# A change to a kernel

A Trainium2 kernel in raw Bass. Each change is traced through the code before it is run; then its result is given, and at the end why.

## The inputs

From the reference program:

~~~python
kernel_name = 'mk_seq_postln_d2_jaxref_r8_98fd07'
~~~

The reference program's inputs, by name, type and shape:

~~~text
L0_attn_hidden_states: float32 [1, 1024, 512]
L0_attn_w_q_down: float32 [512, 192]
L0_attn_w_q_up_nope: float32 [192, 4096]
L0_attn_w_q_up_rope: float32 [192, 2048]
L0_attn_w_kv_down: float32 [512, 64]
L0_attn_w_k_rope: float32 [512, 64]
L0_attn_w_uk: float32 [4096, 64]
L0_attn_w_uv: float32 [4096, 64]
L0_attn_w_out: float32 [4096, 512]
L0_ffn_W: float32 [512, 512]
L0_ffn_b: float32 [512]
L0_ffn_A: float32 [64, 512]
L0_ffn_B: float32 [512, 64]
L0_ffn_gate_w: float32 [4, 512]
L0_ffn_gate_b: float32 [4]
L1_attn_w_qkv: float32 [1536, 512]
L1_attn_q_ln_w: float32 [512]
L1_attn_q_ln_b: float32 [512]
L1_attn_k_ln_w: float32 [512]
L1_attn_k_ln_b: float32 [512]
L1_attn_w_out: float32 [512, 512]
L1_ffn_ln_w: float32 [512]
L1_ffn_gate_w: float32 [1792, 512]
L1_ffn_up_w: float32 [1792, 512]
L1_ffn_down_w: float32 [512, 1792]
~~~

## The kernel

This version passes the check below. Parts that the changes do not touch are left out, as marked.

~~~python
from contextlib import ExitStack
import numpy as np
import concourse.bass as bass
from concourse import mybir
F32 = mybir.dt.float32
F32R = mybir.dt.float32r
BF16 = mybir.dt.bfloat16
ACT = mybir.ActivationFunctionType
ALU = mybir.AluOpType
AX = mybir.AxisListType
P = 128
S = 1024
D = 512
ST = S // P
DK = D // P
BANK = 512
# ... lines 17 to 28 left out
class Alloc:
    def __init__(self, nc, ctx):
        self.nc, self.ctx = nc, ctx
    def sb(self, name, shape, dt=F32):
        return self.ctx.enter_context(self.nc.sbuf_tensor(name, shape, dt))
    def ps(self, name, shape, dt=F32):
        return self.ctx.enter_context(self.nc.psum_tensor(name, shape, dt))
    def sem(self, name):
        return self.ctx.enter_context(self.nc.semaphore(name))
# ... lines 38 to 42 left out
        last = pe.matmul(out, l, r, start=start and n == 0, stop=stop and n == len(terms) - 1)
    return last
def stage_latent(nc, io, keep):
    with ExitStack() as ctx:
        al = Alloc(nc, ctx)
# ... lines 48 to 55 left out
        tr = [al.ps(f"tr{i}", [P, DK, P]) for i in range(2)]
        pj = [al.ps(f"pj{i}", [P, BANK]) for i in range(4)]
        pc = al.ps("pc", [P, ST, KVL])
        x_in, wd_in = [al.sem(f"a_x_in{n}") for n in range(2)], al.sem("a_wd_in")
# ... lines 60 to 63 left out
        ckv_ps, done = al.sem("a_ckv_ps"), al.sem("a_done")
# ... lines 65 to 175 left out
def stage_mla(nc, io, keep):
    with ExitStack() as ctx:
        al = Alloc(nc, ctx)
# ... lines 179 to 189 left out
        probs = [al.sb(f"probs{i}", [P, S]) for i in range(4)]
# ... lines 191 to 194 left out
        sc = [al.ps(f"sc{i}", [P, S]) for i in range(2)]
# ... lines 196 to 209 left out
        def load_q(sp, r):
# ... lines 211 to 213 left out
            for w, r0, r1 in ((wa_f, 0, P), (wb_f, P, QL)):
                src = cols("w_q_up_rope", 2 * DR, 2 * DR, r0, r1)
# ... lines 216 to 221 left out
        def load_o(sp, r):
            rows = lambda w: io[w][bass.ds(r * 2 * DV, 2 * DV), :].rearrange("(e d) n -> d e n", e=2)
# ... lines 224 to 228 left out
        with nc.Block() as block:
# ... lines 230 to 247 left out
            def _(pe):
# ... lines 249 to 279 left out
                def score(p, n):
# ... lines 281 to 286 left out
                    rows = slice(i * P, (i + 1) * P)
                    width = (i + 1) * P
                    for c0 in range(0, width, BANK):
                        w = min(BANK, width - c0)
                        keys = slice(c0, c0 + w)
                        diagonal = c0 + w == width
# ... lines 293 to 308 left out
                def values(p, g):
                    pe.wait_ge(pt_ev, NG * p + (8 if g == 0 else NG))
                    if g == 1:
                        pe.wait_ge(acc, 8 * p + 3)
                    for j in range(4 * (g + 1)):
                        off = max(0, j - 4 * g) * P
                        for e in range(2):
                            last = pe.matmul(mb[0][64 * e:64 * e + 64, off:BANK], keep.ckv[:, j, :],
                                             pt[g][:, e, j, off:BANK], start=(j == 0), stop=(j == 4 * g + 3))
                    last.then_inc(pv, 1)
# ... lines 319 to 325 left out
                def out_tile(p, j, more):
# ... lines 327 to 339 left out
                    rows = slice(j * P, (j + 1) * P)
# ... lines 341 to 373 left out
            def _(act):
# ... lines 375 to 396 left out
                def turned(p, n):
                    i, e = n // 2, n % 2
                    for g, (m, j0, nb) in enumerate(groups):
                        if m == n:
                            act.wait_ge(pt_ps, NG * p + g + 1)
                            act.copy(pt[i // 4][:, e, j0:j0 + nb, (i % 4) * P:(i % 4 + 1) * P],
                                     tb[g % 2][:, 0:nb, :]).then_inc(pt_ev, 1)
# ... lines 404 to 436 left out
            def _(dve):
# ... lines 438 to 447 left out
                def rope_queries(r):
                    rope = slice(64, 128)
                    for n in range(6):
# ... lines 451 to 453 left out
                        if n < 4:
                            dve.scalar_tensor_tensor(out=q_f[n // 2][rope, half], in0=bank[rope, :], scalar=SCALE0,
                                                     in1=keep.cos[rope, half], op0=ALU.mult, op1=ALU.mult).then_inc(qdve, 1)
                        else:
                            for e in range(2):
                                rows = slice(64 * e, 64 * e + 64)
# ... lines 460 to 463 left out
                def row_max(p, n):
                    dve.wait_ge(scores, NS * p + n + 1)
                    dve.tensor_reduce(stat[:, 0, n % 4:n % 4 + 1], sc[n % 2][:, 0:(n // 2 + 1) * P], AX.X, ALU.max,
                                      negate=True).then_inc(negmax, 1)
                def normalise(p, n):
                    s, w = n % 4, (n // 2 + 1) * P
                    dve.wait_ge(exped, NS * p + n + 1)
                    dve.reciprocal(stat[:, 2, s:s + 1], stat[:, 1, s:s + 1]).then_inc(recip, 1)
                    dve.wait_ge(recip, NS * p + n + 1)
                    dve.tensor_scalar(probs[s][:, 0:w], probs[s][:, 0:w], stat[:, 2, s:s + 1], None,
                                      ALU.mult).then_inc(pnorm, 1)
                def latent_out(p, g):
                    dve.wait_ge(olat_h, 2 * p + g + 1)
                    half = slice(g * BANK, (g + 1) * BANK)
                    dve.tensor_tensor(ol_l[:, half], mb[0][:], ol_h[:, half].bitcast(F32), ALU.subtract).then_inc(olat_l, 1)
# ... lines 479 to 482 left out
                def pair(p, more):
# ... lines 484 to 495 left out
                    dve.tensor_tensor(wo_l[:], mb[1][:], wo_h[:].bitcast(F32), ALU.subtract).then_inc(wol_ok, 1)
# ... lines 497 to 508 left out
            def _(pool):
                def queries(r):
# ... lines 511 to 517 left out
                    for e in range(2):
                        pool.wait_ge(qh_ok, 2 * r + e + 1)
                        pool.tensor_tensor(q_l[e][:], q_f[e][:], q_h[e][:].bitcast(F32), ALU.subtract).then_inc(ql_ok, 1)
# ... lines 521 to 523 left out
class Norm:
    def __init__(self, al, name, n):
# ... lines 526 to 528 left out
        self.st_ok, self.mv_ok, self.ve_ok, self.sd_ok, self.rs_ok, self.x_ok = (
            al.sem(f"{name}_{s}") for s in ("st", "mv", "ve", "sd", "rs", "x"))
# ... lines 531 to 544 left out
    def apply(self, dve, t, x):
        dve.tensor_scalar(x, x, self.mv[:, t, 0:1], self.rs[:, t:t + 1], ALU.subtract, ALU.mult).then_inc(self.x_ok, 1)
RANKS = (8, 16, 32, 64)
MR = RANKS[-1]
NR = len(RANKS)
CLIP = 8.0
HD1 = 16
SCALE1 = HD1 ** -0.5
def stage_route(nc, io, keep):
    with ExitStack() as ctx:
        al = Alloc(nc, ctx)
# ... lines 556 to 564 left out
        tr = [al.ps(f"c_tr{i}", [P, DK, P]) for i in range(2)]
# ... lines 566 to 569 left out
        w_in, b_in, tr_ps, tr_h, tr_l, ag_ps, ag_ev, route, biased, out_ps, out_ev = (
            al.sem("c_" + n) for n in names.split())
# ... lines 572 to 579 left out
        def shape(n):
            src, dst, cols = jobs[n]
            return src[0].shape[0], src[0].shape[1]
        with nc.Block() as block:
            @block.sync
            def _(sp):
                sp.dma_start(w_f[:], io["L0_ffn_W"].rearrange("(t p) n -> p t n", p=P)).then_inc(w_in, 16)
                sp.dma_start(ag_f[0:MR, :], io["L0_ffn_A"]).then_inc(w_in, 16)
                sp.dma_start(ag_f[MR:MR + NR, :], io["L0_ffn_gate_w"]).then_inc(w_in, 16)
                sp.dma_start(b_f[:], io["L0_ffn_B"].rearrange("(t p) n -> p t n", p=P)).then_inc(w_in, 16)
                sp.dma_start(bias[:], io["L0_ffn_b"].partition_broadcast(P)).then_inc(b_in, 16)
                sp.dma_start(gate_b[:], io["L0_ffn_gate_b"].partition_broadcast(P)).then_inc(b_in, 16)
                sp.dma_start(keep.wqkv[:], io["L1_attn_w_qkv"].rearrange("(t p) n -> p t n", p=P)).then_inc(keep.wqkv_in, 16)
                for n, name in enumerate(("q_ln_w", "q_ln_b", "k_ln_w", "k_ln_b")):
                    sp.dma_start(keep.qk_ln[:, n, :], io["L1_attn_" + name].partition_broadcast(P)).then_inc(keep.ln_in, 16)
            @block.tensor
            def _(pe):
                def turn(n):
                    rows, cols = shape(n)
# ... lines 599 to 645 left out
            def _(act):
                def split(n):
                    rows, cols = shape(n)
                    act.wait_ge(tr_ps, n + 1)
                    dst = jobs[n][1][0]
                    act.copy(dst[:, :, jobs[n][2]], tr[n % 2][0:cols, :, 0:rows]).then_inc(tr_h, 1)
# ... lines 652 to 656 left out
                for n in range(2):
                    act.wait_ge(ag_ps, n + 1)
                    act.copy(ag[:, 4 * n:4 * n + 4, :], pag[n][:]).then_inc(ag_ev, 1)
# ... lines 660 to 663 left out
            def _(dve):
                def split(n):
                    rows, cols = shape(n)
                    dst_h, dst_l = jobs[n][1]
                    dve.wait_ge(tr_h, n + 1)
                    dve.tensor_tensor(dst_l[:, :, jobs[n][2]], tr[n % 2][0:cols, :, 0:rows],
                                      dst_h[:, :, jobs[n][2]].bitcast(F32), ALU.subtract).then_inc(tr_l, 1)
# ... lines 671 to 673 left out
                for n in range(JX):
                    split(n)
                n1.inverse(dve)
                for j in range(ST):
                    n1.apply(dve, j, keep.x[:, j, :])
                    if j >= 1:
                        split(JX + j - 1)
                split(JL - 1)
                scores = ag[:, :, MR:MR + NR]
# ... lines 683 to 688 left out
                dve.tensor_reduce(top[:], scores, AX.X, ALU.max).then_inc(route, 1)
                dve.wait_ge(route, 2)
                dve.tensor_tensor(less[:], scores, top[:].unsqueeze(2).to_broadcast([P, ST, NR]), ALU.is_lt).then_inc(route, 1)
                dve.wait_ge(route, 3)
                for r in range(1, NR - 1):
                    dve.tensor_tensor(less[:, :, r], less[:, :, r], less[:, :, r - 1], ALU.mult).then_inc(route, 1)
                    dve.wait_ge(route, 3 + r)
                for r in range(1, NR):
                    c0, c1 = RANKS[r - 1], RANKS[r]
                    dve.tensor_tensor(ag[:, :, c0:c1], ag[:, :, c0:c1],
                                      less[:, :, r - 1:r].to_broadcast([P, ST, c1 - c0]), ALU.mult).then_inc(route, 1)
                for n in range(JL, JL + 2):
                    split(n)
# ... lines 702 to 717 left out
def stage_qkv(nc, io, keep):
    with ExitStack() as ctx:
        al = Alloc(nc, ctx)
        xT_h, xT_l = al.sb("x2T_h", [P, DK, S], F32R), al.sb("x2T_l", [P, DK, S], F32R)
        NW = 3 * D // P
        wT_h, wT_l = al.sb("wqkvT_h", [P, DK, 3 * D], F32R), al.sb("wqkvT_l", [P, DK, 3 * D], F32R)
        tr = [al.ps(f"d_tr{i}", [P, DK, P]) for i in range(2)]
        po = [al.ps(f"d_po{i}", [P, D]) for i in range(4)]
        nq = Norm(al, "nqk", 2 * ST)
        names = "tr_ps tr_h tr_l out_ps clip scaled_q scaled_k done"
        tr_ps, tr_h, tr_l, out_ps, clip, scaled_q, scaled_k, done = (al.sem("d_" + n) for n in names.split())
        jobs = [([keep.x[:, j, k * P:(k + 1) * P] for k in range(DK)], xT_h, xT_l, slice(j * P, (j + 1) * P)) for j in range(ST)]
        jobs += [([keep.wqkv[:, t, k * P:(k + 1) * P] for k in range(DK)], wT_h, wT_l, slice(t * P, (t + 1) * P)) for t in range(NW)]
        order = [(j, c) for c in range(2) for j in range(ST)] + [(j, 2) for j in range(ST)]
        dest = (keep.q, keep.k, keep.v)
        with nc.Block() as block:
            @block.tensor
            def _(pe):
                pe.wait_ge(keep.wqkv_in, 16)
                for n, (src, h, l, cols) in enumerate(jobs):
                    if n >= 2:
                        pe.wait_ge(tr_l, n - 1)
                    for k in range(DK):
                        last = pe.transpose(tr[n % 2][:, k, :], src[k], keep.ident[:])
                    last.then_inc(tr_ps, 1)
                for n, (j, c) in enumerate(order):
# ... lines 744 to 747 left out
                    rows, cols = slice(j * P, (j + 1) * P), slice(c * D, (c + 1) * D)
                    terms = []
                    for k in range(DK):
                        terms += [(xT_h[:, k, rows], wT_h[:, k, cols]), (xT_l[:, k, rows], wT_h[:, k, cols]),
                                  (xT_h[:, k, rows], wT_l[:, k, cols])]
                    three(pe, po[n % 4][:], terms).then_inc(out_ps, 1)
            @block.scalar
            def _(act):
                for n, (src, h, l, cols) in enumerate(jobs):
                    act.wait_ge(tr_ps, n + 1)
                    act.copy(h[:, :, cols], tr[n % 2][:]).then_inc(tr_h, 1)
                nq.root(act)
            @block.vector
            def _(dve):
                for n, (src, h, l, cols) in enumerate(jobs):
                    dve.wait_ge(tr_h, n + 1)
                    dve.tensor_tensor(l[:, :, cols], tr[n % 2][:], h[:, :, cols].bitcast(F32), ALU.subtract).then_inc(tr_l, 1)
                for n, (j, c) in enumerate(order):
                    dve.wait_ge(out_ps, n + 1)
                    dve.tensor_scalar(dest[c][:, j, :], po[n % 4][:], CLIP, -CLIP, ALU.min, ALU.max).then_inc(clip, 1)
                    if c < 2:
                        dve.wait_ge(clip, n + 1)
                        nq.stats(dve, n, dest[c][:, j, :])
                    if n == 2 * ST:
                        nq.variance(dve)
                nq.inverse(dve)
                dve.wait_ge(keep.ln_in, 64)
                for t in list(range(ST, 2 * ST)) + list(range(ST)):
                    nq.apply(dve, t, dest[t // ST][:, t % ST, :])
                for j in range(ST):
                    dve.wait_ge(nq.x_ok, ST + j + 1)
                    dve.scalar_tensor_tensor(out=keep.q[:, j, :], in0=keep.q[:, j, :], scalar=SCALE1,
                                             in1=keep.qk_ln[:, 0, :], op0=ALU.mult, op1=ALU.mult).then_inc(scaled_q, 1)
                for j in range(ST):
                    dve.wait_ge(scaled_q, j + 1)
                    dve.scalar_tensor_tensor(out=keep.q[:, j, :], in0=keep.qk_ln[:, 1, :], scalar=SCALE1,
                                             in1=keep.q[:, j, :], op0=ALU.mult, op1=ALU.add).then_inc(done, 1)
            @block.gpsimd
            def _(pool):
                pool.wait_ge(keep.ln_in, 64)
                for j in range(ST):
                    pool.wait_ge(nq.x_ok, j + 1)
                    pool.tensor_tensor(keep.k[:, j, :], keep.k[:, j, :], keep.qk_ln[:, 2, :], ALU.mult).then_inc(scaled_k, 1)
                for j in range(ST):
                    pool.wait_ge(scaled_k, j + 1)
                    pool.tensor_tensor(keep.k[:, j, :], keep.k[:, j, :], keep.qk_ln[:, 3, :], ALU.add).then_inc(done, 1)
H1 = 32
HG = 4
GROUPS = H1 // HG
EX = 16
def alibi_columns():
    m = np.arange(1, H1 + 1, dtype=np.float32) * np.float32(8.0 / H1)
    slope = np.float32(1.0) / np.power(np.float32(2.0), m)
    bits = slope.view(np.uint32)
    slope_h = ((bits + np.uint32(0x800)) & np.uint32(0xFFFFF000)).view(np.float32)
    slope_l = slope - slope_h
    q, k = (np.zeros((GROUPS, P, ST, HG, EX), np.float32) for _ in range(2))
    pos = (np.arange(ST)[None, :] * P + np.arange(P)[:, None]).astype(np.float32)[None, :, :, None]
    sh, sl = (x.reshape(GROUPS, 1, 1, HG) for x in (slope_h, slope_l))
    k[..., 0] = k[..., 1] = 1.0
# ... lines 808 to 995 stand in the diff
    with ExitStack() as ctx:
        al = Alloc(nc, ctx)
        xT_h, xT_l = al.sb("x3T_h", [P, DK, S], F32R), al.sb("x3T_l", [P, DK, S], F32R)
        RING = 3
        gT, uT, dT = (al.sb(n, [P, IT, D]) for n in ("gT", "uT", "dT"))
        lnw = al.sb("lnw", [P, D])
        ms, m2 = al.sb("ms", [P, ST]), al.sb("m2", [P, ST])
        n3, n4 = Norm(al, "n3", ST), Norm(al, "n4", ST)
        nr = Norm(al, "nr", ST)
        names = "wo_in ln_in w_in tr_ps tr_h tr_l wt_ps wt_act wt_dve out_ps out_ev nx ms"
        wo_in, ln_in, w_in, tr_ps, tr_h, tr_l, wt_ps, wt_act, wt_dve, out_ps, out_ev, nx, ms_ok = (
            al.sem("g_" + n) for n in names.split())
        w_ins = [al.sem(f"g_w_in{i}") for i in range(RING)]
        tr_src = keep.attn
        with ExitStack() as c1:
            a1 = Alloc(nc, c1)
            wo_f = a1.sb("wo_f", [P, DK, D])
            woT_h, woT_l = a1.sb("woT_h", [P, DK, D], F32R), a1.sb("woT_l", [P, DK, D], F32R)
            stage = a1.sb("w_stage", [P, RING, 3, D])
            tr = [a1.ps(f"g_tr{i}", [P, DK, P]) for i in range(4)]
            po = [a1.ps(f"g_po{i}", [P, D]) for i in range(4)]
            jobs = [([wo_f[:, t, k * P:(k + 1) * P] for k in range(DK)], woT_h, woT_l, slice(t * P, (t + 1) * P)) for t in range(DK)]
            jobs += [([keep.attn[:, j, k * P:(k + 1) * P] for k in range(DK)], xT_h, xT_l, slice(j * P, (j + 1) * P)) for j in range(ST)]
            JX = len(jobs)
            jobs += [([keep.attn[:, j, k * P:(k + 1) * P] for k in range(DK)], xT_h, xT_l, slice(j * P, (j + 1) * P)) for j in range(ST)]
            wjobs = [(t, c) for t in range(IT) for c in range(3)]
            with nc.Block() as block:
                @block.sync
                def _(sp):
                    sp.dma_start(wo_f[:], io["L1_attn_w_out"].rearrange("(t p) n -> p t n", p=P)).then_inc(wo_in, 16)
                    sp.dma_start(lnw[:], io["L1_ffn_ln_w"].partition_broadcast(P)).then_inc(ln_in, 16)
                    for t in range(IT):
                        if t >= RING:
                            sp.wait_ge(wt_ps, 3 * (t - RING) + 3)
                        r = slice(t * P, (t + 1) * P)
                        sp.dma_start(stage[:, t % RING, 0, :], io["L1_ffn_gate_w"][r, :]).then_inc(w_ins[t % RING], 16)
                        sp.dma_start(stage[:, t % RING, 1, :], io["L1_ffn_up_w"][r, :]).then_inc(w_ins[t % RING], 16)
                        sp.dma_start(stage[:, t % RING, 2, :].rearrange("p (k c) -> p k c", k=DK),
                                     io["L1_ffn_down_w"][:, r].rearrange("(k p) c -> p k c", p=P)).then_inc(w_ins[t % RING], 16)
                @block.tensor
                def _(pe):
                    def turn(n):
                        if n >= 2:
                            pe.wait_ge(tr_l, n - 1)
                        for k, src in enumerate(jobs[n][0]):
                            last = pe.transpose(tr[n % 2][:, k, :], src, keep.ident[:])
                        last.then_inc(tr_ps, 1)
                    def turn_weight(m):
                        t, c = wjobs[m]
                        if c == 0:
                            pe.wait_ge(w_ins[t % RING], 48 * (t // RING + 1))
                        if m >= 2:
                            pe.wait_ge((wt_act, wt_dve)[m % 2], m // 2)
                        for k in range(DK):
                            last = pe.transpose(tr[2 + m % 2][:, k, :], stage[:, t % RING, c, k * P:(k + 1) * P], keep.ident[:])
# ... lines 1051 to 1054 left out
                    for j in range(ST):
# ... lines 1056 to 1058 left out
                        rows = slice(j * P, (j + 1) * P)
                        terms = []
                        for k in range(DK):
                            terms += [(xT_h[:, k, rows], woT_h[:, k, :]), (xT_l[:, k, rows], woT_h[:, k, :]),
                                      (xT_h[:, k, rows], woT_l[:, k, :])]
# ... lines 1064 to 1070 left out
                def _(act):
                    def split(n):
                        act.wait_ge(tr_ps, n + 1)
                        act.copy(jobs[n][1][:, :, jobs[n][3]], tr[n % 2][:]).then_inc(tr_h, 1)
                    for n in range(JX):
                        split(n)
                    for m in range(0, len(wjobs), 2):
                        t, c = wjobs[m]
                        act.wait_ge(wt_ps, m + 1)
                        act.copy((gT, uT, dT)[c][:, t, :], tr[2][:].rearrange("p k c -> p (k c)")).then_inc(wt_act, 1)
# ... lines 1081 to 1083 left out
                    for n in range(JX, len(jobs)):
                        split(n)
                @block.vector
                def _(dve):
                    def split(n):
                        dve.wait_ge(tr_h, n + 1)
                        h, l, cols = jobs[n][1:]
                        dve.tensor_tensor(l[:, :, cols], tr[n % 2][:], h[:, :, cols].bitcast(F32), ALU.subtract).then_inc(tr_l, 1)
                    for n in range(JX):
                        split(n)
# ... lines 1094 to 1099 left out
                    def weight(m):
                        t, c = wjobs[m]
                        dve.wait_ge(wt_ps, m + 1)
                        dve.tensor_copy((gT, uT, dT)[c][:, t, :], tr[3][:].rearrange("p k c -> p (k c)")).then_inc(wt_dve, 1)
# ... lines 1104 to 1112 left out
                    dve.tensor_tensor(m2[:], nr.mv[:, :, 0], nr.mv[:, :, 0], ALU.mult).then_inc(ms_ok, 1)
# ... lines 1114 to 1120 left out
                    for j in range(ST):
                        dve.scalar_tensor_tensor(out=keep.attn[:, j, :], in0=keep.x[:, j, :], scalar=nr.rs[:, j:j + 1],
                                                 in1=lnw[:], op0=ALU.mult, op1=ALU.mult).then_inc(nx, 1)
                    for n in range(JX, len(jobs)):
                        split(n)
# ... lines 1126 to 1128 left out
        wh, wl, gu, ex_ok, den_ok, rec_ok, sil_ok, af_ok, ah_ok, al_ok, down, fin = (al.sem("h_" + n) for n in names.split())
        w_h = [[al.sb(f"{n}_h{i}", [P, D], F32R) for n in "gud"] for i in range(2)]
        w_l = [[al.sb(f"{n}_l{i}", [P, D], F32R) for n in "gud"] for i in range(2)]
        ex, den = al.sb("ex", [P, BANK]), al.sb("den", [P, BANK])
        act_f = al.sb("act_f", [P, BANK])
        a_h = [al.sb(f"a_h{i}", [P, BANK], F32R) for i in range(2)]
        a_l = [al.sb(f"a_l{i}", [P, BANK], F32R) for i in range(2)]
# ... lines 1136 to 1138 left out
        with nc.Block() as block:
# ... lines 1140 to 1149 left out
            def _(pe):
                def down_part(n, u, first, last):
                    pe.wait_ge(ah_ok, n + 1)
                    pe.wait_ge(al_ok, n + 1)
                    for j in range(4):
                        rows = slice(j * P, (j + 1) * P)
# ... lines 1156 to 1158 left out
                def make(half):
                    def step(base, n, t, u):
                        first, cols = isinstance(t, int) and t == 0, slice(half * BANK, (half + 1) * BANK)
# ... lines 1162 to 1165 left out
                        for c, dst in ((0, pg[u]), (1, pu[u])):
# ... lines 1167 to 1171 left out
                            three(pe, dst[:], terms).then_inc(gu, 1)
# ... lines 1173 to 1182 left out
            def _(act):
                def step(base, n, t, u):
                    if not (isinstance(n, int) and n < 2):
                        act.wait_ge(down, n - 1)
                    for c, w in enumerate((gT, uT, dT)):
                        src = w[:, t, :] if isinstance(t, int) else w[:, bass.ds(t, 1), :].rearrange("p o c -> p (o c)")
                        act.copy(w_h[u][c][:], src).then_inc(wh, 1)
# ... lines 1190 to 1192 left out
                    act.activation(ex[:], pg[u][:], ACT.Exp, scale=-1.0).then_inc(ex_ok, 1)
                    act.wait_ge(af_ok, n + 1)
                    act.copy(a_h[u][:], act_f[:]).then_inc(ah_ok, 1)
# ... lines 1196 to 1199 left out
            def _(pool):
                def step(base, n, t, u):
                    if not (isinstance(n, int) and n < 2):
                        pool.wait_ge(down, n - 1)
                    for c, w in enumerate((gT, uT, dT)):
                        src = w[:, t, :] if isinstance(t, int) else w[:, bass.ds(t, 1), :].rearrange("p o c -> p (o c)")
                        pool.wait_ge(wh, 3 * n + c + 1)
                        pool.tensor_tensor(w_l[u][c][:], src, w_h[u][c][:].bitcast(F32), ALU.subtract).then_inc(wl, 1)
# ... lines 1208 to 1210 left out
            def _(dve):
                def step(base, n, t, u):
# ... lines 1213 to 1218 left out
                    dve.tensor_tensor(act_f[:], pg[u][:], den[:], ALU.mult).then_inc(sil_ok, 1)
                    dve.wait_ge(sil_ok, n + 1)
                    dve.tensor_tensor(act_f[:], pu[u][:], act_f[:], ALU.mult).then_inc(af_ok, 1)
                    dve.wait_ge(ah_ok, n + 1)
                    dve.tensor_tensor(a_l[u][:], act_f[:], a_h[u][:].bitcast(F32), ALU.subtract).then_inc(al_ok, 1)
# ... lines 1224 to 1237 left out
def program(nc, io, out, upto=9):
    with ExitStack() as ctx:
        al = Alloc(nc, ctx)
        keep = Kept()
        keep.x = al.sb("x_tok", [P, ST, D])
        keep.ident, keep.ident_b = al.sb("ident", [P, P]), al.sb("ident_b", [P, P], BF16)
        keep.mask, keep.mask_t = al.sb("mask", [P, P], BF16), al.sb("mask_t", [P, P], BF16)
# ... lines 1245 to 1254 left out
        with ExitStack() as layer1:
            a1 = Alloc(nc, layer1)
            keep.attn = a1.sb("attn", [P, ST, D])
            with ExitStack() as heads:
                a2 = Alloc(nc, heads)
                keep.q, keep.k, keep.v = (a2.sb("l1_" + n, [P, ST, D]) for n in "qkv")
                with ExitStack() as proj:
                    a3 = Alloc(nc, proj)
                    keep.wqkv, keep.qk_ln = a3.sb("wqkv", [P, 3 * D // P, D]), a3.sb("qk_ln", [P, 4, D])
                    keep.wqkv_in, keep.ln_in = a3.sem("wqkv_in"), a3.sem("ln_in")
# ... lines 1265 to 1272 left out
        with ExitStack() as last:
            stored = Alloc(nc, last).sem("stored")
# ... lines 1275 to 1291 left out
def kernel(**inputs):
# ... lines 1293 to 1296 left out
    io = {n: nc.dram_tensor(f"in_{n}", a.shape, mybir.dt.from_np(a.dtype), kind="ExternalInput").ap()
# ... lines 1298 to 1302 left out
~~~

## The check

Each version is built for the chip and then run in the instruction-level simulator with its race detector on. The run must end, and the outputs must be finite and agree with the reference within bounds. A version can fail by a data race, a semaphore race, a deadlock, NaN or inf, wrong values, a read of memory that it has not written, or a refusal by the build. The simulator fills memory that was never written with NaN and refuses most reads of bytes that still belong to an earlier tile.

## Change 1, to the kernel above

~~~diff
--- before.py
+++ after.py
@@ -808,188 +808,284 @@
     q[..., 2], q[..., 3], q[..., 4], q[..., 5] = sh, sl, -pos, -pos
     k[..., 2], k[..., 3], k[..., 4], k[..., 5] = pos, pos, sh, sl
     return q, k
+CHUNKS = [(j, half) for half in range(2) for j in range(4 * (half + 1))]
+M_STEPS = HG * ST
+E_STEPS = HG * len(CHUNKS)
+def m_step(n):
+    return n % HG, ST - 1 - n // HG
+def chunk_cols(c):
+    j, half = CHUNKS[c]
+    first = max(j * P, half * BANK)
+    return first, (half + 1) * BANK - first
+def alibi_order(with_m):
+    order, m, m_cols, e_cols = [], 0, -3 * S, 0
+    for c in range(len(CHUNKS)):
+        for h in range(HG):
+            while with_m and m < M_STEPS and m_cols <= e_cols:
+                order.append(("m", m))
+                m_cols += (m_step(m)[1] + 1) * P
+                m += 1
+            order.append(("e", HG * c + h))
+            e_cols += chunk_cols(c)[1]
+        if c >= 1:
+            order.append(("pv", c - 1))
+        if c == 7:
+            order.append(("back", 0))
+    order += [("m", n) for n in range(m, M_STEPS if with_m else 0)]
+    return order + [("pv", len(CHUNKS) - 1)]
 def stage_alibi(nc, io, keep):
     with ExitStack() as ctx:
         al = Alloc(nc, ctx)
         qx, kx = al.sb("qx", [P, ST, HG, 64], F32R), al.sb("kx", [P, ST, HG, 64], F32R)
-        qT, kT = al.sb("qT", [P, 2, S], F32R), al.sb("kT", [P, 2, S], F32R)
-        vx = al.sb("vx", [P, ST, HG, 32])
-        probs = [al.sb(f"l1_probs{i}", [P, HG, S]) for i in range(2)]
+        qT, kT = ([al.sb(f"{n}T{u}", [P, 2, S], F32R) for u in range(2)] for n in "qk")
+        vx = [al.sb(f"vx{u}", [P, ST, HG, 32]) for u in range(2)]
+        RING = 3
+        probs = [al.sb(f"l1_probs{i}", [P, HG, BANK]) for i in range(RING)]
         nmax, nmax_h = al.sb("nmax", [P, HG, ST]), al.sb("nmax_h", [P, HG, ST], F32R)
-        nmax_hl = al.sb("nmax_hl", [P, HG, ST, 2])
-        oT = al.sb("oT", [P, S])
-        rsum = al.sb("rsum", [P, ST, HG])
-        sc = [al.ps(f"l1_sc{i}", [P, S]) for i in range(2)]
-        pv, pm = al.ps("l1_pv", [P, S]), al.ps("l1_pm", [P, S])
-        names = ("x_in ones qx_ok kx_ok vx_ok t_ps qT_ok kT_ok scores maxed split mT_ps mT_ok sE exped pv_ps oT_ok "
-                 "back recip done")
-        (x_in, ones, qx_ok, kx_ok, vx_ok, t_ps, qT_ok, kT_ok, scores, maxed, split, mT_ps, mT_ok, sE, exped, pv_ps, oT_ok,
-         back, recip, done) = (al.sem("e_" + n) for n in names.split())
-        STEPS = HG * ST
-        def cols(w, g):
-            return w[:, :, bass.ds(g * (HG * HD1), HG * HD1)].rearrange("p j (h c) -> p j h c", h=HG)
+        nmax_hl = al.sb("nmax_hl", [P, HG, 2, ST])
+        mT = al.sb("mT", [HG * 2 * ST, P], F32R)
+        oT = [al.sb(f"oT{half}", [P, BANK]) for half in range(2)]
+        rsum = al.sb("rsum", [P, 4, HG])
+        sm = [al.ps(f"l1_sm{i}", [P, S]) for i in range(2)]
+        se = [al.ps(f"l1_se{i}", [P, BANK]) for i in range(2)]
+        pv, tr = al.ps("l1_pv", [P, BANK]), al.ps("l1_tr", [P, BANK])
+        names = ("x_in ones built vx_ok t_ps qT_ok kT_ok scores maxed nmaxh split rows_ps rows_in sE exped pv_ps oT_ok "
+                 "back recip tr_free")
+        (x_in, ones, built, vx_ok, t_ps, qT_ok, kT_ok, scores, maxed, nmaxh_ok, split, rows_ps, rows_in, sE, exped, pv_ps,
+         oT_ok, back_ps, recip, tr_free) = (al.sem("e_" + n) for n in names.split())
+        NC, LAST = len(CHUNKS), GROUPS - 1
+        BUILT = 6
+        ROWS = 16 * 2 * HG
+        first_half = 4
+        def cols(w, g, j=slice(None)):
+            return w[:, j, bass.ds(g * (HG * HD1), HG * HD1)].rearrange("p j (h c) -> p j h c", h=HG)
         def rows(h):
             return slice(64 * (h % 2), 64 * (h % 2) + 64), h // 2
+        def phases(eng, phase):
+            with eng.Fori(0, (GROUPS - 2) // 2) as i:
+                for u in range(2):
+                    phase(i * 2 + u, u, True, True)
+            phase(LAST - 1, 0, True, False)
+            phase(LAST, 1, False, False)
         with nc.Block() as block:
             @block.sync
             def _(sp):
                 def load(g):
                     for dst, src in ((qx, "alibi_q"), (kx, "alibi_k")):
-                        sp.dma_start(dst[:, :, :, 0:EX].bitcast(F32), io[src][bass.ds(g, 1)].squeeze(0) if 0 else
-                                     io[src][g]).then_inc(x_in, 16)
+                        sp.dma_start(dst[:, :, :, 0:EX].bitcast(F32), io[src][g]).then_inc(x_in, 16)
+                def maxima(g, u, first=False):
+                    sp.wait_ge(tr_free, 1 if first else 3 * g)
+                    for h in range(HG):
+                        for c in range(2):
+                            src = (2 * h + c) * ST
+                            sp.dma_start(qT[u][64 * (h % 2) + c:64 * (h % 2) + c + 1, h // 2, :].bitcast(F32),
+                                         mT[src:src + ST, :].bitcast(F32)).then_inc(rows_in, 16)
+                def phase(g, u, more):
+                    maxima(g + 1, 1 - u)
+                    if more:
+                        sp.wait_ge(t_ps, 4 * g + 12)
+                        load(g + 3)
                 load(0)
-                with sp.Fori(1, GROUPS) as g:
-                    sp.wait_ge(t_ps, 4 * g)
-                    load(g)
+                sp.wait_ge(t_ps, 4)
+                load(1)
+                maxima(0, 0, first=True)
+                sp.wait_ge(t_ps, 8)
+                load(2)
+                with sp.Fori(0, 2) as i:
+                    for u in range(2):
+                        phase(i * 2 + u, u, True)
+                for g in range(4, LAST):
+                    phase(g, g % 2, g + 3 <= LAST)
             @block.tensor
             def _(pe):
-                def group(g):
+                def build(g, u):
                     pe.wait_ge(x_in, 32 * g + 32)
-                    for n, (src, ok) in enumerate(((qx, qx_ok), (kx, kx_ok))):
-                        pe.wait_ge(ok, 3 * g + 3)
-                        for b in range(2):
-                            if n == 1:
-                                pe.wait_ge(qT_ok, 2 * g + b + 1)
+                    pe.wait_ge(built, BUILT * g + BUILT)
+                    for b in range(2):
+                        for slot, (src, free) in enumerate(((kx, kT_ok), (qx, qT_ok))):
+                            if b == 1:
+                                pe.wait_ge(free, 2 * g + 1)
                             for j in range(ST):
-                                last = pe.transpose(sc[b][:, j * P:(j + 1) * P],
+                                last = pe.transpose(sm[slot][:, j * P:(j + 1) * P],
                                                     src[:, j, 2 * b:2 * b + 2, :].rearrange("p h c -> p (h c)").bitcast(F32),
                                                     keep.ident[:])
                             last.then_inc(t_ps, 1)
-                    def maxima(h):
-                        pe.wait_ge(split, HG * g + h + 1)
-                        if h >= 1:
-                            pe.wait_ge(mT_ok, HG * g + h)
-                        for i in range(ST):
-                            last = pe.transpose(pm[0:2, i * P:(i + 1) * P], nmax_hl[:, h, i, :], keep.ident[:])
-                        last.then_inc(mT_ps, 1)
-                    for n in range(STEPS):
-                        h, i = n // ST, n % ST
-                        r, b = rows(h)
-                        if n < 2:
-                            pe.wait_ge(kT_ok, 2 * g + 2)
-                            pe.wait_ge(qT_ok, 2 * g + 2)
+                def m(g, u, n):
+                    h, i = m_step(n)
+                    r, b = rows(h)
+                    if n < 2:
+                        pe.wait_ge(kT_ok, 2 * g + 2)
+                        pe.wait_ge(qT_ok, 2 * g + 2)
+                    else:
+                        pe.wait_ge(maxed, M_STEPS * g + n - 1)
+                    width = (i + 1) * P
+                    for c0 in range(0, width, BANK):
+                        c1 = min(width, c0 + BANK)
+                        pe.matmul(sm[n % 2][:, c0:c1], qT[u][r, b, i * P:(i + 1) * P], kT[u][r, b, c0:c1],
+                                  start=True, stop=c1 < width)
+                    pe.matmul(sm[n % 2][:, width - P:width], keep.ident_b[:], keep.mask[:],
+                              start=False, stop=True).then_inc(scores, 1)
+                def maxima(g):
+                    pe.wait_ge(split, g + 1)
+                    pe.transpose(tr[0:HG * 2 * ST, 0:P], nmax_hl[:].rearrange("p h c i -> p (h c i)"),
+                                 keep.ident[:]).then_inc(rows_ps, 1)
+                def e(g, u, n):
+                    c, h = n // HG, n % HG
+                    j, half = CHUNKS[c]
+                    r, b = rows(h)
+                    q0, w = chunk_cols(c)
+                    if n == 0:
+                        pe.wait_ge(rows_in, ROWS * g + ROWS)
+                    if n >= 2:
+                        pe.wait_ge(exped, E_STEPS * g + n - 1)
+                    diagonal = q0 == j * P
+                    last = pe.matmul(se[n % 2][:, 0:w], kT[u][r, b, j * P:(j + 1) * P], qT[u][r, b, q0:q0 + w],
+                                     start=True, stop=not diagonal)
+                    if diagonal:
+                        last = pe.matmul(se[n % 2][:, 0:P], keep.ident_b[:], keep.mask_t[:], start=False, stop=True)
+                    last.then_inc(sE, 1)
+                def values(g, u, c):
+                    j, half = CHUNKS[c]
+                    q0, w = chunk_cols(c)
+                    pe.wait_ge(exped, E_STEPS * g + HG * (c + 1))
+                    if c == 0:
+                        pe.wait_ge(vx_ok, g + 1)
+                    if c == first_half:
+                        pe.wait_ge(oT_ok, 2 * g + 1)
+                    for h in range(HG):
+                        last = pe.matmul(pv[32 * h:32 * h + 32, q0 - half * BANK:q0 - half * BANK + w], vx[u][:, j, h, :],
+                                         probs[c % RING][:, h, 0:w], start=(j == 0), stop=(j == 4 * half + 3))
+                    last.then_inc(pv_ps, 1)
+                def back(g, half):
+                    pe.wait_ge(oT_ok, 2 * g + half + 1)
+                    pe.wait_ge(tr_free, 3 * g + 2 * half + 1)
+                    for j in range(4):
+                        last = pe.transpose(tr[:, j * P:(j + 1) * P], oT[half][:, j * P:(j + 1) * P], keep.ident[:])
+                    last.then_inc(back_ps, 1)
+                def phase(g, u, with_m, with_build):
+                    for kind, n in alibi_order(with_m):
+                        if kind == "m":
+                            m(g + 1, 1 - u, n)
+                        elif kind == "e":
+                            e(g, u, n)
+                        elif kind == "pv":
+                            values(g, u, n)
                         else:
-                            pe.wait_ge(maxed, STEPS * g + n - 1)
-                        if i == 3 and h >= 1:
-                            maxima(h - 1)
-                        width = (i + 1) * P
-                        for c0 in range(0, width, BANK):
-                            c1 = min(width, c0 + BANK)
-                            pe.matmul(sc[n % 2][:, c0:c1], qT[r, b, i * P:(i + 1) * P], kT[r, b, c0:c1],
-                                      start=True, stop=c1 < width)
-                        pe.matmul(sc[n % 2][:, width - P:width], keep.ident_b[:], keep.mask[:],
-                                  start=False, stop=True).then_inc(scores, 1)
-                    maxima(HG - 1)
-                    def values(j):
-                        pe.wait_ge(exped, STEPS * g + HG * (j + 1))
-                        if j == 0:
-                            pe.wait_ge(vx_ok, g + 1)
-                        for half in range(j // 4, 2):
-                            c0, c1 = max(j * P, half * BANK), (half + 1) * BANK
-                            for h in range(HG):
-                                last = pe.matmul(pv[32 * h:32 * h + 32, c0:c1], vx[:, j, h, :], probs[j % 2][:, h, c0:c1],
-                                                 start=(j == 0), stop=(j == 4 * half + 3))
-                        last.then_inc(pv_ps, 1)
-                    for n in range(STEPS):
-                        j, h = n // HG, n % HG
-                        r, b = rows(h)
-                        if n < 2:
-                            pe.wait_ge(maxed, STEPS * (g + 1))
-                        else:
-                            pe.wait_ge(exped, STEPS * g + n - 1)
-                        if j == 0:
-                            pe.wait_ge(mT_ok, HG * g + h + 1)
-                        for c0, c1 in ((j * P, BANK), (max(j * P, BANK), S)):
-                            if c0 < c1:
-                                last = pe.matmul(sc[n % 2][:, c0:c1], kT[r, b, j * P:(j + 1) * P], qT[r, b, c0:c1],
-                                                 start=True, stop=not c0 <= j * P < c1)
-                            if c0 <= j * P < c1:
-                                last = pe.matmul(sc[n % 2][:, j * P:(j + 1) * P], keep.ident_b[:], keep.mask_t[:],
-                                                 start=False, stop=True)
-                        last.then_inc(sE, 1)
-                        if h == 2 and j >= 1:
-                            values(j - 1)
-                    values(ST - 1)
-                    pe.wait_ge(oT_ok, 2 * g + 2)
-                    for j in range(ST):
-                        last = pe.transpose(sc[0][:, j * P:(j + 1) * P], oT[:, j * P:(j + 1) * P], keep.ident[:])
-                    last.then_inc(back, 1)
-                def first(g):
-                    group(g)
-                group(0)
-                with pe.Fori(1, GROUPS) as g:
-                    pe.wait_ge(done, g)
-                    group(g)
+                            back(g, n)
+                    if with_m:
+                        pe.wait_ge(tr_free, 3 * g + 2)
+                        maxima(g + 1)
+                    if with_build:
+                        pe.wait_ge(maxed, M_STEPS * (g + 2))
+                        build(g + 2, u)
+                    back(g, 1)
+                build(0, 0)
+                for n in range(M_STEPS):
+                    m(0, 0, n)
+                maxima(0)
+                pe.wait_ge(maxed, M_STEPS)
+                build(1, 1)
+                phases(pe, phase)
             @block.scalar
             def _(act):
-                def group(g):
-                    act.copy(qx[:, :, :, 16:32], cols(keep.q, g)).then_inc(qx_ok, 1)
-                    act.copy(kx[:, :, :, 16:32], cols(keep.k, g)).then_inc(kx_ok, 1)
+                def turned(g, u):
                     for b in range(2):
-                        act.wait_ge(t_ps, 4 * g + b + 1)
-                        act.copy(qT[:, b, :], sc[b][:]).then_inc(qT_ok, 1)
-                    for h in range(HG):
-                        act.wait_ge(mT_ps, HG * g + h + 1)
-                        act.copy(qT[64 * (h % 2):64 * (h % 2) + 2, h // 2, :], pm[0:2, :]).then_inc(mT_ok, 1)
-                    for n in range(STEPS):
-                        j, h = n // HG, n % HG
-                        act.wait_ge(sE, STEPS * g + n + 1)
-                        if h == 0 and j >= 2:
-                            act.wait_ge(pv_ps, ST * g + j - 1)
-                        act.activation(probs[j % 2][:, h, j * P:S], sc[n % 2][:, j * P:S], ACT.Exp).then_inc(exped, 1)
-                    act.wait_ge(pv_ps, ST * g + ST)
-                    act.copy(oT[:, 0:BANK], pv[:, 0:BANK]).then_inc(oT_ok, 1)
-                group(0)
-                with act.Fori(1, GROUPS) as g:
-                    act.wait_ge(t_ps, 4 * g)
-                    group(g)
+                        act.wait_ge(t_ps, 4 * g + 2 * b + 2)
+                        act.copy(qT[u][:, b, :], sm[1][:]).then_inc(qT_ok, 1)
+                def out(g, half):
+                    act.wait_ge(pv_ps, NC * g + (NC if half else first_half))
+                    act.copy(oT[half][:], pv[:]).then_inc(oT_ok, 1)
+                def phase(g, u, with_m, with_build):
+                    for n in range(E_STEPS):
+                        c, h = n // HG, n % HG
+                        act.wait_ge(sE, E_STEPS * g + n + 1)
+                        if h == 0 and c >= RING:
+                            act.wait_ge(pv_ps, NC * g + c - RING + 1)
+                        w = chunk_cols(c)[1]
+                        act.activation(probs[c % RING][:, h, 0:w], se[n % 2][:, 0:w], ACT.Exp).then_inc(exped, 1)
+                        if c == first_half + 1 and h == 0:
+                            out(g, 0)
+                    out(g, 1)
+                    if with_build:
+                        turned(g + 2, u)
+                turned(0, 0)
+                turned(1, 1)
+                phases(act, phase)
             @block.vector
             def _(dve):
-                def group(g):
-                    dve.tensor_copy(qx[:, :, :, 32:48], cols(keep.q, g)).then_inc(qx_ok, 1)
-                    dve.tensor_copy(kx[:, :, :, 48:64], cols(keep.k, g)).then_inc(kx_ok, 1)
-                    dve.wait_ge(qx_ok, 3 * g + 2)
-                    dve.tensor_tensor(qx[:, :, :, 48:64], cols(keep.q, g), qx[:, :, :, 32:48].bitcast(F32),
-                                      ALU.subtract).then_inc(qx_ok, 1)
-                    dve.wait_ge(kx_ok, 3 * g + 2)
-                    dve.tensor_tensor(kx[:, :, :, 32:48], cols(keep.k, g), kx[:, :, :, 48:64].bitcast(F32),
-                                      ALU.subtract).then_inc(kx_ok, 1)
+                def turned(g, u):
                     for b in range(2):
-                        dve.wait_ge(t_ps, 4 * g + 3 + b)
-                        dve.tensor_copy(kT[:, b, :], sc[b][:]).then_inc(kT_ok, 1)
-                    for n in range(STEPS):
-                        h, i = n // ST, n % ST
-                        dve.wait_ge(scores, STEPS * g + n + 1)
-                        dve.tensor_reduce(nmax[:, h, i:i + 1], sc[n % 2][:, 0:(i + 1) * P], AX.X, ALU.max,
-                                          negate=True).then_inc(maxed, 1)
-                        if i == ST - 1:
-                            dve.wait_ge(maxed, STEPS * g + n + 1)
-                            dve.tensor_copy(nmax_h[:, h, :], nmax[:, h, :]).then_inc(recip, 1)
-                            dve.wait_ge(recip, (HG + 1) * g + h + 1)
-                            dve.tensor_copy(nmax_hl[:, h, :, 0], nmax_h[:, h, :].bitcast(F32))
-                            dve.tensor_tensor(nmax_hl[:, h, :, 1], nmax[:, h, :], nmax_h[:, h, :].bitcast(F32),
-                                              ALU.subtract).then_inc(split, 1)
-                    dve.wait_ge(pv_ps, ST * g + ST)
-                    dve.tensor_copy(oT[:, BANK:S], pv[:, BANK:S]).then_inc(oT_ok, 1)
-                    dve.wait_ge(back, g + 1)
-                    byhead = sc[0][:].rearrange("p (j h c) -> p j h c", j=ST, h=HG)
+                        dve.wait_ge(t_ps, 4 * g + 2 * b + 1)
+                        dve.tensor_copy(kT[u][:, b, :], sm[0][:]).then_inc(kT_ok, 1)
+                def m(g, n):
+                    h, i = m_step(n)
+                    dve.wait_ge(scores, M_STEPS * g + n + 1)
+                    dve.tensor_reduce(nmax[:, h, i:i + 1], sm[n % 2][:, 0:(i + 1) * P], AX.X, ALU.max,
+                                      negate=True).then_inc(maxed, 1)
+                def maxima(g, first=False):
+                    dve.wait_ge(maxed, M_STEPS * (g + 1))
+                    dve.tensor_copy(nmax_h[:], nmax[:]).then_inc(nmaxh_ok, 1)
+                    dve.wait_ge(nmaxh_ok, g + 1)
+                    dve.tensor_copy(nmax_hl[:, :, 0, :], nmax_h[:].bitcast(F32))
+                    dve.tensor_tensor(nmax_hl[:, :, 1, :], nmax[:], nmax_h[:].bitcast(F32), ALU.subtract).then_inc(split, 1)
+                    if not first:
+                        dve.wait_ge(rows_in, ROWS * g)
+                    dve.wait_ge(rows_ps, g + 1)
+                    dve.tensor_copy(mT[:], tr[0:HG * 2 * ST, 0:P]).then_inc(tr_free, 1)
+                def normalise(g, half):
+                    dve.wait_ge(back_ps, 2 * g + half + 1)
+                    byhead = tr[:].rearrange("p (j h c) -> p j h c", j=4, h=HG)
                     dve.reciprocal(rsum[:], byhead[:, :, :, HD1]).then_inc(recip, 1)
-                    dve.wait_ge(recip, (HG + 1) * (g + 1))
-                    dve.tensor_tensor(cols(keep.attn, g), byhead[:, :, :, 0:HD1],
-                                      rsum[:].unsqueeze(3).to_broadcast([P, ST, HG, HD1]), ALU.mult).then_inc(done, 1)
-                group(0)
-                with dve.Fori(1, GROUPS) as g:
-                    group(g)
+                    dve.wait_ge(recip, 2 * g + half + 1)
+                    dve.tensor_tensor(cols(keep.attn, g, slice(4 * half, 4 * half + 4)), byhead[:, :, :, 0:HD1],
+                                      rsum[:].unsqueeze(3).to_broadcast([P, 4, HG, HD1]), ALU.mult).then_inc(tr_free, 1)
+                def phase(g, u, with_m, with_build):
+                    for kind, n in alibi_order(with_m):
+                        if kind == "m":
+                            m(g + 1, n)
+                        elif kind == "back":
+                            normalise(g, n)
+                    if with_m:
+                        maxima(g + 1)
+                    if with_build:
+                        turned(g + 2, u)
+                    normalise(g, 1)
+                turned(0, 0)
+                for n in range(M_STEPS):
+                    m(0, n)
+                maxima(0, first=True)
+                turned(1, 1)
+                phases(dve, phase)
             @block.gpsimd
             def _(pool):
-                pool.memset(vx[:], 0.0).then_inc(ones, 1)
-                pool.wait_ge(ones, 1)
-                pool.memset(vx[:, :, :, HD1:HD1 + 1], 1.0).then_inc(ones, 1)
-                pool.wait_ge(ones, 2)
-                pool.tensor_copy(vx[:, :, :, 0:HD1], cols(keep.v, 0)).then_inc(vx_ok, 1)
-                with pool.Fori(1, GROUPS) as g:
-                    pool.wait_ge(pv_ps, ST * g)
-                    pool.tensor_copy(vx[:, :, :, 0:HD1], cols(keep.v, g)).then_inc(vx_ok, 1)
+                def group(g, u):
+                    pool.tensor_copy(qx[:, :, :, 16:32], cols(keep.q, g)).then_inc(built, 1)
+                    pool.tensor_copy(qx[:, :, :, 32:48], cols(keep.q, g)).then_inc(built, 1)
+                    pool.tensor_copy(kx[:, :, :, 16:32], cols(keep.k, g)).then_inc(built, 1)
+                    pool.tensor_copy(kx[:, :, :, 48:64], cols(keep.k, g)).then_inc(built, 1)
+                    pool.wait_ge(built, BUILT * g + 4)
+                    pool.tensor_tensor(qx[:, :, :, 48:64], cols(keep.q, g), qx[:, :, :, 32:48].bitcast(F32),
+                                       ALU.subtract).then_inc(built, 1)
+                    pool.tensor_tensor(kx[:, :, :, 32:48], cols(keep.k, g), kx[:, :, :, 48:64].bitcast(F32),
+                                       ALU.subtract).then_inc(built, 1)
+                def values(g, u):
+                    pool.tensor_copy(vx[u][:, :, :, 0:HD1], cols(keep.v, g)).then_inc(vx_ok, 1)
+                group(0, 0)
+                for u in range(2):
+                    pool.memset(vx[u][:], 0.0).then_inc(ones, 1)
+                    pool.wait_ge(ones, 2 * u + 1)
+                    pool.memset(vx[u][:, :, :, HD1:HD1 + 1], 1.0).then_inc(ones, 1)
+                    pool.wait_ge(ones, 2 * u + 2)
+                    values(u, u)
+                pool.wait_ge(t_ps, 4)
+                group(1, 1)
+                with pool.Fori(1, GROUPS // 2) as i:
+                    for u in range(2):
+                        g = i * 2 + u
+                        pool.wait_ge(t_ps, 4 * g)
+                        group(g, u)
+                        pool.wait_ge(pv_ps, NC * (g - 1))
+                        values(g, u)
 IM = 1792
 IT = IM // P
 def stage_gated(nc, io, keep, upto=9):
~~~

### Trace

**Step 1. Hunks, in order.**
- New helpers: `CHUNKS`, `M_STEPS`, `E_STEPS`, `m_step`, `chunk_cols`, `alibi_order`.
- Buffers: `qT`, `kT`, `vx` doubled; `probs` becomes a ring of 3 with 512 columns; `mT` added; `oT` split by half; `rsum` halved. PSUM is `sm` 2x4 KiB, `se` 2x2 KiB, `pv`, `tr`.
- Semaphores: 20 names, among them `built`, `rows_ps`, `rows_in`, `back_ps`, `tr_free`.
- `phases`: loop for g=0..5, then `phase(LAST - 1, 0, True, False)`, then `phase(LAST, 1, False, False)`.
- sync: loads of `qx`/`kx`, and DMAs of `mT` rows into `qT`.
- tensor: `build`, `m`, `maxima`, `e`, `values`, `back`.
- scalar: `turned`, `out`, exponentials. vector: `turned`, `m`, `maxima`, `normalise`. gpsimd: the splits and `vx`.

**Step 2. Constants and space.** CHUNKS has 4 + 8 = 12 entries, so NC=12, E_STEPS=48 and M_STEPS=32. GROUPS is 8 and LAST is 7. PSUM takes 4+2+1+1 = 8 banks, exactly full. The names string and the tuple both have 20 entries. SBUF per partition: the old `qT`, `kT`, `vx`, `probs`, `oT` took 16+4+32+4 = 56 KiB, and the new ones take 32+8+24+4 = 68 KiB plus 0.5 KiB for `mT`. The visible long-lived tensors (`x`, `attn`, `q`, `k`, `v`, with `qx`, `kx`) add 96 KiB, so the growth does not approach 208 KiB on the printed lines.

**Step 3. Does the load order let x_in be met early?** `load(1)` follows `t_ps`>=4, `load(2)` follows 8, and `load(g + 3)` follows 4g+12. Each is one complete build later, and `build` itself waits `x_in` at 32g+32. No two groups' loads are in flight together. On gpsimd, `group(g)` waits `t_ps`>=4g, so the old `qx` has been read. The subtracts wait `built`>=6g+4 and PE waits 6g+6.

**Step 4. Building into sm.** t_ps runs kx b0 at 4g+1, qx b0 at 4g+2, kx b1 at 4g+3, qx b1 at 4g+4. Vector waits 4g+2b+1 and scalar waits 4g+2b+2, which match. b=1 waits `kT_ok`/`qT_ok` >= 2g+1. In a phase, `pe.wait_ge(maxed, M_STEPS * (g + 2))` covers every reduction of group g+1 before `sm` is rewritten. For g=0 that is 64, the end of `m(1, ...)`. `kT[u]` is overwritten only after transposes that PE issued behind all of `e(g)`, and the Trainium skill's TensorE page says matmuls complete in program order. Scalar overwrites `qT[u]` after waiting for all 48 `sE`.

**Step 5. Can the row DMAs strike live qT bytes?** `maxima(g)` on sync waits 3g (1 for the first). Vector reaches that increment after all `maxed` of group g, so the m matmuls of g have finished, and `e` waits `rows_in`>=128g+128. Eight DMAs of 16 make 128. Vector waits `rows_in`>=128g before refilling `mT`, hence the next eight cannot mix with the previous eight. The flat order of rows (h c i) and 128 columns gives i*128+p, as a `qT` row wants. The source is [8,128] and the destination one row of 1024; whether the builder takes unequal shapes of equal size is not visible. Both sides are bitcast to F32, so no cast arises.

**Step 6. probs, se and pv.** For c>=3, scalar waits `pv_ps`>=12g+c-2, which frees slot c%3; c=11 waits 12g+9, meaning chunk 8 is done. A new group's first chunks follow `out(g, 1)`, which waited 12g+12. `e` at n=2 waits exped 48g+1; at n=47, 48g+46. For n=0 of the next group, `values` of chunk 11 has waited for all 48. Chunk 4 starts `pv` anew after `oT_ok`>=2g+1. Scalar gives that after step n=20, when `pv_ps` is 12g+4; PE issued chunk 3's values after n=19, so no cycle arises. The next group's chunk 0 is behind `back(g, 1)`, which waits `oT_ok`>=2g+2.

**Step 7. vx.** Both copies are filled at the start. For g=2, gpsimd waits `pv_ps`>=12, the end of group 0's reads; for g=7 it waits 72, after group 5. `build(g + 2)` in phase g needs gpsimd past its wait for 12g, which phase g-1 satisfied.

**Step 8. tr and tr_free, run by hand.** The increments are the `mT` copy in vector `maxima` and the multiply in `normalise`.
- Prologue: `maxima(0, first=True)` brings 1.
- Phase 0: `back(0, 0)` waits 3*0+0+1 = 1, normalise gives 2. PE `maxima(1)` waits 2, vector gives 3. `back(0, 1)` waits 0+2+1 = 3, normalise gives 4.
- Phase 3: starts at 10. `back(3, 0)` waits 10, gives 11; the maxima waits 11, gives 12; `back(3, 1)` waits 12, gives 13.
- Phase 6: starts at 19. `back` waits 19, gives 20; `if with_m` is true, waits 20, gives 21; `back(6, 1)` waits 21, gives 22.

**Step 9. Is the last phase counted the same way?** Phase 7 is called with with_m False. `back(7, 0)` waits 21+0+1 = 22, which is met, and `normalise(7, 0)` gives 23. Vector then skips `maxima(g + 1)` under `if with_m:`, so there is no third increment. PE reaches `back(7, 1)`, whose line `pe.wait_ge(tr_free, 3 * g + 2 * half + 1)` asks for 21+2+1 = 24.

Can anything else supply the 24th? The only remaining increment is in `normalise(7, 1)`, which starts with `dve.wait_ge(back_ps, 2 * g + half + 1)`, i.e. 16. `back_ps` is at 15 after `back(7, 0)`, and the sixteenth comes from `back(7, 1)` itself. PE waits for vector and vector waits for PE. Sync only waits on `tr_free` (its last is 21), and scalar and gpsimd never touch it. The total before the wait is 1 + 7*3 + 1 = 23.

**Step 10. Remaining hazards.** PE `maxima(g + 1)` overwrites `tr` only after `tr_free`>=3g+2, when `normalise(g, 0)` has read it. `nmax_hl` is rewritten a group after vector waited `rows_ps`. `oT[0]` for g+1 is written after `pv_ps` 12(g+1)+4, later on PE than `back(g, 0)`. Vector and PE walk the same `alibi_order`, so neither m nor back is taken in another order. No race appears in these.

**Step 11. Weighing.** The cycle at the last group's second `back` holds on every schedule: 24 is asked for, 23 is reachable. The only competitor met earlier would be a refusal over the [8,128] to [1,1024] DMA shape, which the printed lines do not settle. The forecast is a hang in group 7, with PE on `tr_free` and vector on `back_ps`.

Verdict before the run: it deadlocks (chance of passing: 3 in 100).

### Result

The version deadlocked.

~~~text
DeadlockException: Deadlock detected!
simulate(): machine quiescent with 15 timeline(s) still parked — deadlock:
  Core 0: DVE waits for PE, PE waits for DVE.
  The program has branches, so an instruction said to be still to come may never run.
  Core 0: DVE is stuck at I-7132 (Reciprocal, kernel.py:1038): e_back (Sem200) is 15 and must be >= 16. PE I-5875 (Matmult, kernel.py:963) would add 1, but comes 3 instructions after I-5872, where PE is stuck.
  Core 0: PE is stuck at I-5872 (Matmult, kernel.py:963): e_tr_free (Sem202) is 23 and must be >= 24. DVE I-7134 (TensorTensor, kernel.py:1040) would add 1, but comes 1 instruction after I-7132, where DVE is stuck.
  Core 0: ACT is stuck at I-7237 (EventSemaphore, just before kernel.py:1170): barrier_Pool_Activation_PE_DVE_SP_release (Sem97) is 0 and m
~~~

## Trying a fix

Step 9 found this fault: PE's wait of 24 on `e_tr_free` in `back(7, 1)` assumes a `mT` copy that the last phase skips, so the count stays 23, `e_back` stays 15, and DVE's reciprocal waits for 16. The wait must count that copy only when `with_m` holds; the printed message is cut at ACT's barrier.

~~~diff
--- before.py
+++ after.py
@@ -957,7 +957,7 @@
                                          probs[c % RING][:, h, 0:w], start=(j == 0), stop=(j == 4 * half + 3))
                     last.then_inc(pv_ps, 1)
-                def back(g, half):
+                def back(g, half, with_m=True):
                     pe.wait_ge(oT_ok, 2 * g + half + 1)
-                    pe.wait_ge(tr_free, 3 * g + 2 * half + 1)
+                    pe.wait_ge(tr_free, 3 * g + (2 * half if with_m else half) + 1)
                     for j in range(4):
                         last = pe.transpose(tr[:, j * P:(j + 1) * P], oT[half][:, j * P:(j + 1) * P], keep.ident[:])
@@ -979,5 +979,5 @@
                         pe.wait_ge(maxed, M_STEPS * (g + 2))
                         build(g + 2, u)
-                    back(g, 1)
+                    back(g, 1, with_m)
                 build(0, 0)
                 for n in range(M_STEPS):
~~~

With `with_m` False, `back(7, 1)` asks for 23, which `normalise(7, 0)` supplies after its last read of `tr`. The transposes then raise `back_ps` to 16 and release vector. Groups 0 to 6 keep their counts, and no buffer grows. Asking for only 22 would have let PE overwrite `tr` too early. A wrong value or a race that the hang hid remains possible, but the other printed counts agree, so a pass is likely. Chance of passing: 89 in 100.

The patched version passed the check.

The run confirms that group 7 finishes and that the outputs agree with the reference; the patched version was not run on a chip. The patch cures the fault: 3g+3 stays wherever the `mT` copy runs, and 3g+2 suffices where it does not. It adds no order beyond the release of `tr` and gives up no overlap and no part of the change. The printed lines show no second place to mend.

## Why change 1 failed

The rule comes from the code's counts: a wait may not ask for an increment that only work behind that same wait releases. Before the change each group ran the same steps, so one formula per group held; PE also waited for `done` at g before the next group.

In the last phase, all that the wait must protect is `normalise(7, 0)`'s reading of `tr`. A chip would hang too (not run), since the Trainium skill's page on debugging hangs names unsatisfiable semaphore waits as a cause.

The trace in hindsight. Step 9 decided it, on the counts of step 8. Step 5's doubt about the [8,128] to [1,1024] row DMA is settled as far as the build and simulator go: the version was built and ran to group 7, and the patched version keeps that DMA and passes. The space sum in step 2 covered printed tensors only, and the build accepted the total. The run showed no second fault behind the hang.

To carry over. When a semaphore target is a formula per phase and one producer sits under a flag such as `if with_m:`, count the increments in the phases where the flag is off, and compare the running total with every wait there and in the phases after.
